# Re-timing the end of the slot-attention rounds: the last slot updates of batches 1–3, their transposes into the shared PSUM bank, the first expert norm and the Gelu table load

A Trainium2 kernel in raw Bass, reviewed for correctness before it was run.

## The reference

~~~python
import numpy as np
import jax
import jax.numpy as jnp
def _softmax(x, axis=-1):
    return jax.nn.softmax(x, axis=axis)
def _gelu(x):
    return jax.nn.gelu(x, approximate=True)
def _silu(x):
    return jax.nn.silu(x)
def _sigmoid(x):
    return jax.nn.sigmoid(x)
def _layernorm(x, axis=-1, eps=1e-05):
    m = jnp.mean(x, axis=axis, keepdims=True)
    v = jnp.var(x, axis=axis, keepdims=True)
    return (x - m) / jnp.sqrt(v + eps)
def _scatter_add(tgt, idx, src, axis=0):
    return tgt.at[idx].add(src)
def _segment_sum(src, seg, n):
    return jax.ops.segment_sum(src, seg, n)
kernel_name = 'mk_xattn_ffn_d1_seqx_r8_72af74'
def setup_inputs(seed: int=0):
    np.random.seed(seed)
    _w = jnp.asarray
    def _rec_inputs():
        import jax
        import jax.numpy as jnp
        _rk = jax.random.key(seed)
        x = -9.806e-05 + 1 * jax.random.normal(jax.random.fold_in(_rk, 1), (4, 512, 128), jnp.float32)
        _lenS = 512 - jax.random.randint(jax.random.fold_in(_rk, 7), (4,), 0, max(1, 512 // 4) + 1, jnp.int32)
        _lenS2 = 77 - jax.random.randint(jax.random.fold_in(_rk, 8), (4,), 0, max(1, 77 // 4) + 1, jnp.int32)
        _ctx_1024P = jax.random.normal(jax.random.fold_in(_rk, 11), (4, 16, 128), jnp.float32)
        _ctx_1024c = jax.random.dirichlet(jax.random.fold_in(_rk, 511), 0.3 * jnp.ones((16,), jnp.float32), (4, 77))
        _ctx_1024t = jnp.einsum('bsk,bkd->bsd', _ctx_1024c, _ctx_1024P)
        _ctx_1024t = _ctx_1024t * jax.lax.rsqrt(jnp.mean(jnp.square(_ctx_1024t)) + 1e-12) * 0.953939
        ctx_1024 = -1.52775e-05 + 0.999936 * (_ctx_1024t + 0.3 * jax.random.normal(jax.random.fold_in(_rk, 611), (4, 77, 128), jnp.float32))
        return (x, ctx_1024)
    x, ctx_1024 = _rec_inputs()
    def _L0_xattn_setup():
        import jax, jax.numpy as jnp
        import numpy as np
        D = 128
        NUM_ITERS = 3
        EPS = 1e-06
        SCALE = D ** (-0.5)
        def rmsnorm(x, w, eps=EPS):
            return x * jax.lax.rsqrt(jnp.mean(x * x, axis=-1, keepdims=True) + eps) * w
        def gru_cell(x, h, wih, whh, bih, bhh):
            gx = x @ wih.T + bih
            gh = h @ whh.T + bhh
            xr, xz, xn = jnp.split(gx, 3, axis=-1)
            hr, hz, hn = jnp.split(gh, 3, axis=-1)
            r = jax.nn.sigmoid(xr + hr)
            z = jax.nn.sigmoid(xz + hz)
            n = jnp.tanh(xn + r * hn)
            return (1.0 - z) * n + z * h
        key = jax.random.key(seed)
        ks = jax.random.split(key, 8)
        B, K, M, d = (8, 64, 512, D)
        w_std = d ** (-0.5)
        return {'slots': jax.random.normal(ks[0], (B, K, d), jnp.float32), 'P': jax.random.normal(ks[1], (B, M, d), jnp.float32), 'Wq': jax.random.normal(ks[2], (d, d), jnp.float32) * w_std, 'Wk': jax.random.normal(ks[3], (d, d), jnp.float32) * w_std, 'Wv': jax.random.normal(ks[4], (d, d), jnp.float32) * w_std, 'gru_wih': jax.random.normal(ks[5], (3 * d, d), jnp.float32) * w_std, 'gru_whh': jax.random.normal(ks[6], (3 * d, d), jnp.float32) * w_std, 'gru_bih': jnp.zeros((3 * d,), jnp.float32), 'gru_bhh': jnp.zeros((3 * d,), jnp.float32), 'slot_norm_w': jnp.ones((d,), jnp.float32), 'input_norm_w': jnp.ones((d,), jnp.float32)}
    _L0_xattn_all = _L0_xattn_setup()
    _L0_xattn_in = {k: v for k, v in _L0_xattn_all.items() if k in ('Wq', 'Wk', 'Wv', 'gru_wih', 'gru_whh', 'gru_bih', 'gru_bhh', 'slot_norm_w', 'input_norm_w')}
    del _L0_xattn_all
    def _L0_ffn_setup():
        import jax, jax.numpy as jnp
        import numpy as np
        TOP_K = 2
        def _gelu(x):
            return jax.nn.gelu(x, approximate=False)
        key = jax.random.key(seed)
        ks = jax.random.split(key, 6)
        B, S, D, F, E = (2, 256, 128, 256, 8)
        sc_g = 1.0 / np.sqrt(D)
        def xav(k, shape, fan_in, fan_out):
            lim = np.sqrt(6.0 / (fan_in + fan_out))
            return jax.random.uniform(k, shape, jnp.float32, -lim, lim)
        return {'x': jax.random.normal(ks[0], (B, S, D), jnp.float32), 'Wg': xav(ks[1], (D, E), D, E), 'Wu': xav(ks[2], (E, D, F), D, F), 'Wd': xav(ks[3], (E, F, D), F, D), 'W1': xav(ks[4], (D, F), D, F), 'W2': xav(ks[5], (F, D), F, D)}
    _L0_ffn_all = _L0_ffn_setup()
    _L0_ffn_in = {k: v for k, v in _L0_ffn_all.items() if k in ('Wg', 'Wu', 'Wd', 'W1', 'W2')}
    del _L0_ffn_all
    return {'x': x, 'ctx_1024': ctx_1024, 'L0_xattn_Wq': _L0_xattn_in['Wq'], 'L0_xattn_Wk': _L0_xattn_in['Wk'], 'L0_xattn_Wv': _L0_xattn_in['Wv'], 'L0_xattn_gru_wih': _L0_xattn_in['gru_wih'], 'L0_xattn_gru_whh': _L0_xattn_in['gru_whh'], 'L0_xattn_gru_bih': _L0_xattn_in['gru_bih'], 'L0_xattn_gru_bhh': _L0_xattn_in['gru_bhh'], 'L0_xattn_slot_norm_w': _L0_xattn_in['slot_norm_w'], 'L0_xattn_input_norm_w': _L0_xattn_in['input_norm_w'], 'L0_ffn_Wg': _L0_ffn_in['Wg'], 'L0_ffn_Wu': _L0_ffn_in['Wu'], 'L0_ffn_Wd': _L0_ffn_in['Wd'], 'L0_ffn_W1': _L0_ffn_in['W1'], 'L0_ffn_W2': _L0_ffn_in['W2']}
def reference(x, ctx_1024, L0_xattn_Wq, L0_xattn_Wk, L0_xattn_Wv, L0_xattn_gru_wih, L0_xattn_gru_whh, L0_xattn_gru_bih, L0_xattn_gru_bhh, L0_xattn_slot_norm_w, L0_xattn_input_norm_w, L0_ffn_Wg, L0_ffn_Wu, L0_ffn_Wd, L0_ffn_W1, L0_ffn_W2):
    import jax
    import jax.numpy as jnp
    def _L0_xattn_ref(slots, P, Wq, Wk, Wv, gru_wih, gru_whh, gru_bih, gru_bhh, slot_norm_w, input_norm_w):
        import jax, jax.numpy as jnp
        import numpy as np
        D = 128
        NUM_ITERS = 3
        EPS = 1e-06
        SCALE = D ** (-0.5)
        def rmsnorm(x, w, eps=EPS):
            return x * jax.lax.rsqrt(jnp.mean(x * x, axis=-1, keepdims=True) + eps) * w
        def gru_cell(x, h, wih, whh, bih, bhh):
            gx = x @ wih.T + bih
            gh = h @ whh.T + bhh
            xr, xz, xn = jnp.split(gx, 3, axis=-1)
            hr, hz, hn = jnp.split(gh, 3, axis=-1)
            r = jax.nn.sigmoid(xr + hr)
            z = jax.nn.sigmoid(xz + hz)
            n = jnp.tanh(xn + r * hn)
            return (1.0 - z) * n + z * h
        Pn = rmsnorm(P, input_norm_w)
        k_proj = Pn @ Wk.T
        v_proj = Pn @ Wv.T
        for _ in range(NUM_ITERS):
            sn = rmsnorm(slots, slot_norm_w)
            q_proj = sn @ Wq.T
            scores = jnp.einsum('bkd,bmd->bkm', q_proj, k_proj) * SCALE
            attn = jax.nn.softmax(scores, axis=-2)
            attn = attn / (jnp.sum(attn, axis=-1, keepdims=True) + EPS)
            updates = jnp.einsum('bkm,bmd->bkd', attn, v_proj)
            slots = gru_cell(updates, slots, gru_wih, gru_whh, gru_bih, gru_bhh)
        return slots
    def _L0_ffn_ref(x, Wg, Wu, Wd, W1, W2):
        import jax, jax.numpy as jnp
        import numpy as np
        TOP_K = 2
        def _gelu(x):
            return jax.nn.gelu(x, approximate=False)
        B, S, D = x.shape
        E = Wu.shape[0]
        T = B * S
        xt = x.reshape(T, D)
        probs = jax.nn.softmax(xt @ Wg, axis=-1)
        topv, topi = jax.lax.top_k(probs, TOP_K)
        topv = topv / jnp.sum(topv, axis=-1, keepdims=True)
        cw = jnp.zeros((T, E), x.dtype).at[jnp.arange(T)[:, None], topi].set(topv)
        h = _gelu(jnp.einsum('td,edf->tef', xt, Wu))
        y = jnp.einsum('tef,efd->ted', h, Wd)
        moe = jnp.einsum('ted,te->td', y, cw)
        shared = _gelu(xt @ W1) @ W2
        return (shared + moe).reshape(B, S, D)
    x = x + _L0_xattn_ref(_layernorm(x, axis=-1), ctx_1024, L0_xattn_Wq, L0_xattn_Wk, L0_xattn_Wv, L0_xattn_gru_wih, L0_xattn_gru_whh, L0_xattn_gru_bih, L0_xattn_gru_bhh, L0_xattn_slot_norm_w, L0_xattn_input_norm_w)
    x = x + _L0_ffn_ref(_layernorm(x, axis=-1), L0_ffn_Wg, L0_ffn_Wu, L0_ffn_Wd, L0_ffn_W1, L0_ffn_W2)
    return x
_drawn_inputs = setup_inputs
def setup_inputs(seed=0):
    import zlib
    import numpy as np
    out = dict(_drawn_inputs(seed))
    spreads = {'L0_xattn_gru_bih': (0.0, 0.1),
     'L0_xattn_gru_bhh': (0.0, 0.1),
     'L0_xattn_slot_norm_w': (1.0, 0.2),
     'L0_xattn_input_norm_w': (1.0, 0.2)}
    factors = {}
    for name, (base, spread) in spreads.items():
        noise = np.random.default_rng([zlib.crc32(name.encode()), seed]).standard_normal(out[name].shape)
        drawn = base * np.exp(spread * noise) if base else spread * noise
        out[name] = jnp.asarray(drawn.astype(out[name].dtype))
    for name, factor in factors.items():
        out[name] = (out[name] * factor).astype(out[name].dtype)
    return out
~~~

## The kernel before

This version passed the check below.

Parts that the change does not touch are left out, as marked.

~~~python
import concourse.bass as bass
from concourse import mybir
from contextlib import ExitStack
def slot_attention_moe_kernel(nc: bass.Bass, x, ctx_in, Wq, Wk, Wv, Wih, Whh, bih, bhh,
                              slot_w, input_w, Wg, Wu, Wd, W1, W2, out):
    fp32 = mybir.dt.float32
    f32r = mybir.dt.float32r
    ALU = mybir.AluOpType
    ACT = mybir.ActivationFunctionType
    AX = mybir.AxisListType
    B, S, D = x.shape
    M = ctx_in.shape[1]
    E, _, F = Wu.shape
    P = 128
    NT = S // P
    ROUNDS = 3
    STEPS = ROUNDS * B
    LAST = STEPS - B
    SCALE = float(D) ** -0.5
    RMS_EPS, SUM_EPS, LN_EPS = 1e-6, 1e-6, 1e-5
    FH = F // P
    NF = (E + 1) * FH
    NX = E * FH
    GATES = 3 * D
    NQ = 2 * NT
    WCOLS = 2 * NF * P
    WPART = WCOLS // LAST
    ROUTE = 9
    LAG = 4
    UPR, GR, HLR = 3, 3, 6
    VLOW = [0, 1, 3, 6, 9, 13, 16]
    GLOW = [f for f in range(NF) if f not in VLOW]
    ctx = ExitStack()
    with ctx:
        def sb(name, shape, dt=fp32):
            return ctx.enter_context(nc.sbuf_tensor(name, shape, dt))
        def sem(name):
            return ctx.enter_context(nc.semaphore(name))
# ... lines 39 to 130 left out
        bank = [ctx.enter_context(nc.psum_tensor(f"bank{i}", [P, S], fp32)) for i in range(8)]
        SMALL, SCORE, RMSB, SUMB, RB, ZB, HNB, XNB = bank
        VALS = [bank[4], bank[5], bank[7], bank[4]]
        T, MID, Y = bank[1], bank[2], bank[7]
        UP = [bank[0], bank[3], bank[4]]
        CB = [bank[5], bank[6]]
# ... lines 137 to 194 left out
        def _(pool):
# ... lines 196 to 209 left out
            def low_half(s, b):
                pool.wait_ge(hi_ready, s + 1)
                nc.gpsimd.tensor_tensor(in_lo[:, b * S:(b + 1) * S], h_t[:, b, :],
                                        in_hi[:, b * S:(b + 1) * S].bitcast(fp32), ALU.subtract).then_inc(lo_ready, 1)
            def body(k, b, lo):
                on = lambda first, last: lo is None or first <= lo <= last
                if on(-2, STEPS - 3):
# ... lines 217 to 243 left out
            ln_pow(B, 0)
            def difference(s):
                pool.wait_ge(n_act, s + 1)
                pool.wait_ge(zd_ready, s)
                b = s % B
                nc.gpsimd.tensor_tensor(diff[:], h_t[:, b, :], nn[:, b % 2, :], ALU.subtract).then_inc(diff_ready, 1)
            difference(STEPS - 2)
            def chunk(c, static):
                for f in GLOW:
                    if f == 8 and static == 0:
# ... lines 254 to 264 left out
        def _(act):
# ... lines 266 to 276 left out
            def first_slots(b):
                act.wait_ge(ln_turned, b + 1)
                nc.scalar.activation(h_t[:, b, :], bank[6 + b % 2][:], ACT.Copy).then_inc(ln_copied, 1)
            def square(s, b, lo):
                if lo is None or lo >= B:
                    act.wait_ge(h_ready, s - B + 1)
# ... lines 283 to 294 left out
            def body(k, b, lo, fill=lambda: None):
                on = lambda first, last: lo is None or first <= lo <= last
                if on(0, STEPS - 1):
                    act.wait_ge(attn_ready, k + 1)
# ... lines 299 to 302 left out
                    nc.scalar.activation(expo[:, p, :], score[:, p, :], ACT.Exp, bias=nmax[:, p:p + 1],
                                         scale=ctx_rms[:, (b + 1) % B:(b + 1) % B + 1],
                                         accum_out=esum[:, p:p + 1]).then_inc(exp_ready, 1)
                if on(-2, STEPS - 3):
                    high_half((b + 2) % B)
                fill()
                if on(1, STEPS - 1):
                    candidate(k - 1, (b - 1) % 2)
                if on(0, STEPS - 1):
                    if on(1, STEPS - 1):
                        act.wait_ge(rn_ready, k)
                    act.wait_ge(hn_done, k + 1)
                    nc.scalar.activation(hn[:], HNB[:], ACT.Identity, scale=0.5, bias=half_b[:, 2:3]).then_inc(hn_act, 1)
                    act.wait_ge(r_done, k + 1)
                    nc.scalar.activation(tr[:], RB[:], ACT.Tanh, scale=0.5, bias=half_b[:, 0:1]).then_inc(r_act, 1)
                    act.wait_ge(z_done, k + 1)
                    nc.scalar.activation(tz[:, b % 2, :], ZB[:], ACT.Tanh, scale=0.5, bias=half_b[:, 1:2]).then_inc(z_act, 1)
                if on(-2, STEPS - 3):
                    act.wait_ge(rms_spread, k + 3)
                    nc.scalar.activation(rms_b[:], RMSB[0:M, :], ACT.Copy).then_inc(rms_copied, 1)
                if on(0, STEPS - 4):
                    square(k + 3, (b + 3) % B, None if lo is None else lo + 3)
            def context_sums():
                act.wait_ge(in_ctx, 16)
                for b in range(B):
                    nc.scalar.activation(ctx_sq[:, b * D:(b + 1) * D], ctx_tok[:, b, :], ACT.Square,
                                         accum_out=ctx_ss[:, b:b + 1]).then_inc(ctx_squared, 1)
                first_slots(1)
                square(1, 1, 1)
            def first_values():
                act.wait_ge(pads_zeroed, 1)
# ... lines 334 to 342 left out
            square(0, 0, 0)
            body(-2, (-2) % B, -2, context_sums)
            act.wait_ge(gru_turned, 2)
            nc.scalar.activation(whh_hi[:], bank[5][:, 0:GATES], ACT.Copy).then_inc(whh_hi_ready, 1)
            act.wait_ge(valw_done, 1)
            nc.scalar.activation(val_w[:], bank[3][:, 0:GATES], ACT.Copy, scale=cols[:, 7:8]).then_inc(valw_ready, 1)
            act.wait_ge(ctx_rstd, 1)
            body(-1, (-1) % B, -1, first_values)
            vals_high(3)
            act.wait_ge(pads_zeroed, 2)
            act.wait_ge(bias_ready, 1)
            body(0, 0, 0, lambda: first_slots(3))
            with act.Fori(1, LAST - B + 2, B) as i:
                for j in range(B):
                    body(i + j, (1 + j) % B, None)
            def expert_input(b):
                act.wait_ge(ln_turned, B + b + 1)
                nc.scalar.activation(xn_t[:], MID[:], ACT.Copy).then_inc(ln_copied, 1)
                nc.scalar.activation(in_hi[:, bass.ds(b * S, S)], MID[:], ACT.Copy).then_inc(xn_hi_ready, 1)
            def first_input():
                nc.scalar.activation(warm[:], ones[:], ACT.Gelu)
                expert_input(0)
            for k in range(LAST + 1, STEPS - 1):
                body(k, k % B, k)
            body(STEPS - 1, (STEPS - 1) % B, STEPS - 1, first_input)
            def gap(b):
                act.wait_ge(gap_arg, b + 1)
                nc.scalar.activation(tgap[:], arg[:], ACT.Tanh).then_inc(gap_ready, 1)
            def hidden_high(c, f, wrapped):
                if f >= FH:
                    act.wait_ge(scaled, NX * c + f - FH + 1)
                if f >= HLR or wrapped:
                    act.wait_ge(down_done, NF * c + f - HLR + 1)
                if f == 0 and not wrapped:
                    act.wait_ge(xn_done, STEPS)
                src = gc if f >= FH else g
                nc.scalar.activation(g_hi[:, f % HLR, :], src[:, f % GR, :], ACT.Copy).then_inc(g_hi_ready, 1)
            def copy_y(c):
                act.wait_ge(down_done, NF * (c + 1))
                nc.scalar.activation(y_t, Y[:], ACT.Copy).then_inc(y_copied, 1)
            def chunk(c, static):
                for f in range(NF):
                    if f == 3 and static == 0:
                        gap(0)
                        candidate(STEPS - 1, (STEPS - 1) % 2)
                    if f == LAG and static != 0:
                        copy_y(c - 1)
                    if f == 9 and static != B - 1:
                        expert_input(c + 1)
                    if f == 15 and static != B - 1:
                        gap(c + 1)
                    if GR <= f < GR + FH:
                        act.wait_ge(v_lo_ready, len(VLOW) * c + f - GR + 1)
                    if f == 17 and static != B - 1:
                        act.wait_ge(cw_turned, c + 2)
                    act.wait_ge(up_done, NF * c + f + 1)
                    nc.scalar.activation(g[:, f % GR, :], UP[f % UPR][:], ACT.Gelu).then_inc(gelu_done, 1)
                    if f:
                        if f == 1 or f == 2:
                            act.wait_ge(gelu_done, NF * c + f)
                        hidden_high(c, f - 1, static != 0)
# ... lines 404 to 413 left out
        def _(dve):
# ... lines 415 to 422 left out
            nc.vector.tensor_copy(sel[:], sel_sum[:].unsqueeze(2).broadcast_to([2 * NQ, NQ, P])).then_inc(sel_ready, 1)
            def rows_at(b, j):
                return x_tok[:, bass.ds(b * NT + j, 1), :].rearrange("p o d -> p (o d)")
            def ln_spread(slot, b):
                for j in range(NT):
                    nc.vector.bn_stats(bn[:, slot, j, :], rows_at(b, j)).then_inc(ln_stats, 1)
            def ln_gather(slot):
                for j in range(NT):
                    nc.vector.bn_aggr(mv[:, slot, j, :], bn[:, slot, j, :]).then_inc(ln_mv, 1)
            def ln_args(n, slot):
                dve.wait_ge(ln_mv, NT * (n + 1))
                nc.vector.tensor_scalar(var_e[:, slot, :], mv[:, slot, :, 1], LN_EPS, None, ALU.add).then_inc(ln_var, 1)
            def ln_stat(n, slot, b):
                ln_spread(slot, b)
                dve.wait_ge(ln_stats, NT * (n + 1))
                ln_gather(slot)
                ln_args(n, slot)
            def normalise(n, slot, b, turned):
                dve.wait_ge(ln_rstd, n + 1)
                if turned is not None:
# ... lines 443 to 462 left out
            def vals_low(b):
# ... lines 464 to 466 left out
                nc.vector.scalar_tensor_tensor(vals_lo[0:M, b, :], VALS[b][0:M, 0:GATES], ctx_rms[:, b:b + 1],
                                               vals_hi[0:M, b, :].bitcast(fp32), ALU.mult, ALU.subtract).then_inc(vals_ready, 1)
            def reset(s):
                dve.wait_ge(r_act, s + 1)
                dve.wait_ge(hn_act, s + 1)
                nc.vector.scalar_tensor_tensor(rn[:], tr[:], 1.0, hn[:], ALU.add, ALU.mult).then_inc(rn_ready, 1)
            def argument(s):
                dve.wait_ge(xn_done, s + 1)
                dve.wait_ge(rn_ready, s + 1)
                nc.vector.tensor_tensor(pre[:], rn[:], XNB[:], ALU.add).then_inc(pre_ready, 1)
            def difference(s, b):
                dve.wait_ge(n_act, s + 1)
                nc.vector.tensor_tensor(diff[:], h_t[:, b, :], nn[:, b % 2, :], ALU.subtract).then_inc(diff_ready, 1)
            def scaled_difference(s, b):
                dve.wait_ge(diff_ready, s + 1)
                nc.vector.scalar_tensor_tensor(zd[:], tz[:, b % 2, :], 1.0, diff[:], ALU.add, ALU.mult).then_inc(zd_ready, 1)
            def new_slots(s, b):
                dve.wait_ge(zd_ready, s + 1)
                nc.vector.scalar_tensor_tensor(h_t[:, b, :], zd[:], 0.5, nn[:, b % 2, :],
                                               ALU.mult, ALU.add).then_inc(h_ready, 1)
# ... lines 487 to 492 left out
            def weights(s, p):
                nc.vector.scalar_tensor_tensor(attn[:], expo[:, p, :], rsum[:, p:p + 1], SUMB[0:M, :],
                                               ALU.mult, ALU.mult).then_inc(attn_ready, 1)
            def row_arguments():
                dve.wait_ge(ln_stats, NT * (B + 1))
                ln_gather(0)
                ln_args(B, 0)
            def body(k, b, lo, fills=()):
                on = lambda first, last: lo is None or first <= lo <= last
                fill = lambda i: fills[i]() if i < len(fills) and fills[i] else None
                if on(0, STEPS - 1):
                    dve.wait_ge(sum_spread, k + 1)
# ... lines 505 to 507 left out
                    weights(k, b % 2)
                if lo == -1:
                    dve.wait_ge(scores_done, 1)
                    dve.wait_ge(rms_copied, 1)
                if on(-1, STEPS - 2):
                    p = (b + 1) % 2
                    bn_ = (b + 1) % B
                    nc.vector.tensor_tensor_reduce(out=score[:, p, :], in0=SCORE[0:M, :], in1=rms_b[:], scale=1.0,
                                                   scalar=-3.0e38, op0=ALU.mult, op1=ALU.max,
                                                   accum_out=smax[:, p:p + 1]).then_inc(score_ready, 1)
                    if lo == -1:
                        dve.wait_ge(ctx_rstd, 1)
                    dve.wait_ge(score_ready, k + 2)
                    nc.vector.tensor_scalar(nmax[:, p:p + 1], smax[:, p:p + 1], ctx_rms[:, bn_:bn_ + 1], -1.0,
                                            ALU.mult, ALU.mult).then_inc(nmax_ready, 1)
                if lo == STEPS - 1:
                    row_arguments()
                if on(1, STEPS - 1):
                    reset(k - 1)
                fill(0)
                if on(-2, STEPS - 3):
                    dve.wait_ge(sq_summed, k + 3)
                    nc.vector.tensor_scalar(stat[:, 0:NT], SMALL[:, 0:NT], 1.0 / D, RMS_EPS,
                                            ALU.mult, ALU.add).then_inc(rms_arg, 1)
                if on(1, LAST):
                    if lo is None or lo == 1:
                        dve.wait_ge(in_ffn, 64)
                    part = bass.ds((k - 1) * WPART, WPART)
                    nc.vector.tensor_scalar(w_hi[:, part], w_ffn[:, part], 1.0, None, ALU.mult).then_inc(w_hi_ready, 1)
                if on(-1, STEPS - 2):
                    p = (b + 1) % 2
                    dve.wait_ge(exp_ready, k + 2)
                    nc.vector.reciprocal(rsum[:, p:p + 1], esum[:, p:p + 1]).then_inc(rsum_ready, 1)
                if on(0, STEPS - 1):
                    weights_low(k, b % 2, lo == 0)
                if on(1, STEPS - 1):
                    argument(k - 1)
                fill(1)
                if on(-1, STEPS - 2):
                    dve.wait_ge(attn_summed, k + 2)
                    nc.vector.tensor_scalar(stat[:, NT:NQ], SMALL[:, NT:NQ], SUM_EPS, None, ALU.add).then_inc(sum_arg, 1)
                    dve.wait_ge(sum_arg, k + 2)
                    nc.vector.reciprocal(fac[:, NT:NQ], stat[:, NT:NQ]).then_inc(sum_ready, 1)
                if on(-2, STEPS - 2):
                    if on(-2, STEPS - 3):
                        dve.wait_ge(rms_ready, k + 3)
                    if on(-1, STEPS - 2):
                        dve.wait_ge(sum_ready, k + 2)
                    else:
                        dve.wait_ge(fac_set, 1)
                    nc.vector.tensor_copy(fac_hl[:, 0:NQ], fac[:]).then_inc(fac_hi, 1)
                    dve.wait_ge(fac_hi, k + 3)
                    nc.vector.tensor_tensor(fac_hl[:, NQ:2 * NQ], fac[:], fac_hl[:, 0:NQ].bitcast(fp32),
                                            ALU.subtract).then_inc(fac_split, 1)
                if on(1, STEPS - 2):
                    difference(k - 1, (b - 1) % B)
                if on(-2, STEPS - 2):
                    dve.wait_ge(fac_turned, k + 3)
                    nc.vector.tensor_copy(fac_row[:], SMALL[0:2 * NQ, P:2 * P]).then_inc(row_ready, 1)
                if on(1, STEPS - 2):
                    scaled_difference(k - 1, (b - 1) % B)
                    new_slots(k - 1, (b - 1) % B)
                fill(2)
            def context_means():
                normalise(1, 1, 1, None)
                dve.wait_ge(ctx_squared, B)
                nc.vector.tensor_scalar(ctx_ms[:], ctx_ss[:], 1.0 / D, RMS_EPS, ALU.mult, ALU.add).then_inc(ctx_mean, 1)
            split_keys()
            body(-2, (-2) % B, -2, (None, context_means))
            dve.wait_ge(in_x[2], 16)
            ln_stat(2, 0, 2)
            def second_norm():
                dve.wait_ge(whh_hi_ready, 1)
                nc.vector.tensor_tensor(whh_lo[:], bank[5][:, 0:GATES], whh_hi[:].bitcast(fp32),
                                        ALU.subtract).then_inc(whh_ready, 1)
                normalise(2, 0, 2, 1)
            def first_values():
                nc.vector.tensor_tensor(half_b[:, 0:2], cols[:, 0:2], cols[:, 3:5], ALU.add).then_inc(bias_sum, 1)
                nc.vector.tensor_copy(half_b[:, 2:3], cols[:, 5:6]).then_inc(bias_sum, 1)
                dve.wait_ge(in_x[3], 16)
                ln_spread(1, 3)
                vals_low(0)
                dve.wait_ge(bias_sum, 2)
                nc.vector.tensor_scalar(half_b[:], half_b[:], 0.5, None, ALU.mult).then_inc(bias_ready, 1)
            def last_norm():
                vals_low(3)
                normalise(3, 1, 3, 2)
            body(-1, (-1) % B, -1, (second_norm, first_values))
            dve.wait_ge(ln_stats, NT * B)
            ln_gather(1)
            vals_low(1)
            ln_args(3, 1)
            vals_low(2)
            body(0, 0, 0, (last_norm,))
            with dve.Fori(1, LAST - B + 2, B) as i:
                for j in range(B):
                    body(i + j, (1 + j) % B, None)
            def residual(b, turned=T):
                dve.wait_ge(h_turned, b + 1)
                nc.vector.tensor_tensor(x_tok[:, b * NT:(b + 1) * NT, :], x_tok[:, b * NT:(b + 1) * NT, :],
                                        turned[:].rearrange("p (j d) -> p j d", d=D), ALU.add).then_inc(x1_ready, 1)
            def input_low(b):
                dve.wait_ge(xn_hi_ready, b + 1)
# ... lines 611 to 613 left out
            def compare_logits(b):
                own = lg[:].unsqueeze(3).broadcast_to([P, NT, E, E])
                other = lg[:].unsqueeze(2).broadcast_to([P, NT, E, E])
                dve.wait_ge(logits_done, b + 1)
                nc.vector.tensor_copy(lg[:], T[:, 0:NT * E].rearrange("p (j e) -> p j e", e=E)).then_inc(route, 1)
                dve.wait_ge(route, ROUTE * b + 1)
                nc.vector.tensor_tensor(eq[:], other, own, ALU.is_equal).then_inc(route, 1)
                nc.vector.tensor_tensor(gt[:], other, own, ALU.is_gt).then_inc(route, 1)
            def break_ties(b):
                flat = lambda t: t[:].rearrange("p j e f -> p j (e f)")
                dve.wait_ge(route, ROUTE * b + 2)
                nc.vector.tensor_tensor(flat(tie), flat(eq), earlier[:].rearrange("p e f -> p (e f)").unsqueeze(1)
                                        .broadcast_to([P, NT, E * E]), ALU.mult).then_inc(route, 1)
                dve.wait_ge(route, ROUTE * b + 4)
                nc.vector.tensor_tensor(flat(ahead), flat(tie), flat(gt), ALU.add).then_inc(route, 1)
            def sum_of_two(b):
                dve.wait_ge(route, ROUTE * b + 5)
                nc.vector.reduce_sum(rank[:], ahead[:], AX.X).then_inc(route, 1)
                dve.wait_ge(route, ROUTE * b + 6)
                nc.vector.scalar_tensor_tensor(top[:], rank[:], 1.5, lg[:], ALU.is_lt, ALU.mult).then_inc(route, 1)
                nc.vector.tensor_scalar(half_top[:], rank[:], 1.5, 0.5, ALU.is_lt, ALU.mult).then_inc(route, 1)
                dve.wait_ge(route, ROUTE * b + 7)
                nc.vector.reduce_sum(pair[:], top[:], AX.X).then_inc(route, 1)
                dve.wait_ge(route, ROUTE * b + 9)
                nc.vector.scalar_tensor_tensor(arg[:], pair[:].unsqueeze(2).broadcast_to([P, NT, E]), -0.5, lg[:],
                                               ALU.mult, ALU.add).then_inc(gap_arg, 1)
            def weigh_experts(b, first):
# ... lines 641 to 644 left out
                    dve.wait_ge(cw_turned, b)
                nc.vector.tensor_copy(cw_hl[:, :, 0, :], cw[:]).then_inc(cw_chain, 1)
                dve.wait_ge(cw_chain, 2 * b + 2)
                nc.vector.tensor_tensor(cw_hl[:, :, 1, :], cw[:], cw_hl[:, :, 0, :].bitcast(fp32),
                                        ALU.subtract).then_inc(cw_split, 1)
            def weight_rows(b):
                dve.wait_ge(cw_turned, b + 1)
                nc.vector.tensor_scalar(cw_row[:, bass.ds(b * S, S)], MID[0:2 * E, :], 1.0, None,
                                        ALU.mult).then_inc(cwrow_ready, 1)
            def row_statistics():
                dve.wait_ge(x1_ready, 1)
                ln_spread(0, 0)
            for k in range(LAST + 1, STEPS - 2):
                body(k, k % B, k)
            body(STEPS - 2, (STEPS - 2) % B, STEPS - 2, (lambda: residual(0, MID), row_statistics))
            body(STEPS - 1, (STEPS - 1) % B, STEPS - 1, (lambda: normalise(B, 0, 0, 3), lambda: residual(1)))
            input_low(0)
            dve.wait_ge(x1_ready, 2)
            ln_spread(0, 1)
            dve.wait_ge(mask_ready, 1)
            compare_logits(0)
            break_ties(0)
            sum_of_two(0)
            reset(STEPS - 1)
            weigh_experts(0, True)
            argument(STEPS - 1)
            weight_rows(0)
            def store(c):
                dve.wait_ge(y_turned, c + 1)
                own = bass.ds(c * NT, NT)
                nc.vector.tensor_tensor(y_out[:, own, :], x_tok[:, own, :], T[:].rearrange("p (j d) -> p j d", d=D),
                                        ALU.add).then_inc(y_added, 1)
            def low_half(c, f):
                dve.wait_ge(g_hi_ready, NF * c + f + 1)
                src = gc if f >= FH else g
                nc.vector.tensor_tensor(g_lo[:, f % HLR, :], src[:, f % GR, :], g_hi[:, f % HLR, :].bitcast(fp32),
                                        ALU.subtract).then_inc(v_lo_ready, 1)
            def between(c, f, static):
                last, prepare = STEPS - 1, static != B - 1
                if static == 0:
                    if f == 3:
                        scaled_difference(last - 1, (last - 1) % B)
                    if f == 5:
                        new_slots(last - 1, (last - 1) % B)
                    if f == 7:
                        residual(2)
                    if f == 10:
                        scaled_difference(last, last % B)
                    if f == 14:
                        new_slots(last, last % B)
                    if f == 17:
                        residual(3)
                else:
                    if f == 5:
                        store(c - 1)
                    if prepare and f in (0, 3):
                        if f == 0:
                            dve.wait_ge(x1_ready, B)
                        for j in range(NT // 2) if f == 0 else range(NT // 2, NT):
                            nc.vector.bn_stats(bn[:, 0, j, :], rows_at(c + 1, j)).then_inc(ln_stats, 1)
                if not prepare:
                    return
                if f == 4:
                    ln_gather(0)
                    ln_args(B + c + 1, 0)
                if f == 6:
                    normalise(B + c + 1, 0, c + 1, B + c + 1)
                if f == 9:
                    input_low(c + 1)
                if f == 11:
                    compare_logits(c + 1)
                if f == 12:
                    break_ties(c + 1)
                if f == 13:
                    sum_of_two(c + 1)
                if f == 15:
                    weigh_experts(c + 1, False)
            def chunk(c, static):
                for f in range(NF):
                    if f >= FH:
                        e = (f - FH) // FH
                        if f == 4 and static != B - 1:
                            dve.wait_ge(ln_stats, NT * (B + c + 2))
                        if f % FH == 0:
                            dve.wait_ge(cw_spread, E * c + e + 1)
                        if f < FH + GR:
                            if static != 0:
                                prior = NF - GR + f % GR
                                if prior in VLOW:
                                    dve.wait_ge(v_lo_ready, len(VLOW) * (c - 1) + VLOW.index(prior) + 1)
                                else:
                                    dve.wait_ge(g_lo_ready, len(GLOW) * (c - 1) + GLOW.index(prior) + 1)
                        elif f - GR in VLOW:
                            dve.wait_ge(v_lo_ready, len(VLOW) * c + VLOW.index(f - GR) + 1)
                        else:
                            dve.wait_ge(g_lo_ready, len(GLOW) * c + GLOW.index(f - GR) + 1)
                        dve.wait_ge(gelu_done, NF * c + f + 1)
# ... lines 742 to 752 left out
        def _(pe):
# ... lines 754 to 791 left out
            idle(bank[7], 4)
            def body(k, b, lo, fills=()):
                on = lambda first, last: lo is None or first <= lo <= last
                fill = lambda i: fills[i]() if i < len(fills) and fills[i] else None
# ... lines 796 to 864 left out
                if on(0, STEPS - 1):
                    if on(1, STEPS - 1):
                        pe.wait_ge(pre_ready, k)
                    if lo == 0:
                        pe.wait_ge(ln_copied, B)
                    context(XNB, 2, True).then_inc(xn_done, 1)
# ... lines 871 to 880 left out
            def fourth_slots():
                pe.wait_ge(vals_ready, 3)
                turn_norm(3, 1, bank[7])
            body(-2, (-2) % B, -2, (None, lambda: idle(bank[7], 4), lambda: turn_norm(1, 1, bank[7])))
            turn_gru(1)
            pe.wait_ge(in_wv, 16)
            pe.wait_ge(wih_ready, 1)
            nc.tensor.matmul(bank[3][:, 0:GATES], wv_nat[:], wih_t[:], start=True, stop=True).then_inc(valw_done, 1)
            idle(bank[4], 4)
            body(-1, (-1) % B, -1, (first_values, lambda: turn_norm(2, 0, bank[6]), fourth_values))
            pe.wait_ge(vals_ready, 2)
            pe.wait_ge(ln_copied, 3)
            body(0, 0, 0, (None, fourth_slots))
            with pe.Fori(1, LAST - B + 2, B) as i:
                for j in range(B):
                    body(i + j, (1 + j) % B, None)
            def turn_h(b, dst=T):
                pe.wait_ge(h_ready, STEPS - B + b + 1)
                if b == 0:
                    pe.wait_ge(rms_copied, STEPS)
                elif b == 1:
                    pe.wait_ge(score_ready, STEPS)
                elif b == 2:
                    pe.wait_ge(route, 1)
                else:
                    pe.wait_ge(route, ROUTE + 1)
                for j in range(NT):
                    last = nc.tensor.transpose(dst[:, j * P:(j + 1) * P], h_t[:, b, j * P:(j + 1) * P], ident[:])
                last.then_inc(h_turned, 1)
            def logits(b):
                pe.wait_ge(xn_hi_ready, b + 1)
                for j in range(NT):
                    last = nc.tensor.matmul(T[:, j * E:(j + 1) * E], xn_t[:, j * P:(j + 1) * P], wg_sb[:],
                                            start=True, stop=True)
                last.then_inc(logits_done, 1)
            def turn_weights(b):
                pe.wait_ge(cw_split, b + 1)
                for j in range(NT):
                    last = nc.tensor.transpose(MID[0:2 * E, j * P:(j + 1) * P],
                                               cw_hl[:, j, :, :].rearrange("p a e -> p (a e)").bitcast(fp32), ident[:])
                last.then_inc(cw_turned, 1)
            def up(c, f, first):
                own = bass.ds(c * S, S)
                n = slice(f * P, (f + 1) * P)
                if f == 0:
                    pe.wait_ge(xn_lo_ready, c + 1)
                if f >= FH and f % FH == 0:
                    e = f // FH - 1
                    if e == 0:
                        if not first:
                            pe.wait_ge(cwrow_ready, c + 1)
                            pe.wait_ge(scaled, NX * c)
                    else:
                        if e >= 2 or not first:
                            pe.wait_ge(scaled, NX * c + FH * (e - 1))
                if f >= UPR or not first:
                    pe.wait_ge(gelu_done, NF * c + f - UPR + 1)
                split_mm(UP[f % UPR][:], w_hi[:, n], w_lo[:, n], in_hi[:, own], in_lo[:, own]).then_inc(up_done, 1)
                if f >= FH and f % FH == 0 and not (first and f <= 2 * FH):
                    spread_weights(c, f // FH - 1)
            def spread_weights(c, e):
                nc.tensor.matmul(CB[e % 2][:], sel[:, e, :], cw_row[:, bass.ds(c * S, S)],
                                 start=True, stop=True).then_inc(cw_spread, 1)
            def down(c, f, static):
                if f in VLOW:
                    pe.wait_ge(v_lo_ready, len(VLOW) * c + VLOW.index(f) + 1)
                else:
                    pe.wait_ge(g_lo_ready, len(GLOW) * c + GLOW.index(f) + 1)
                if f == 0 and static != 0:
                    pe.wait_ge(y_copied, c)
                n = slice((NF + f) * P, (NF + f + 1) * P)
# ... lines 952 to 958 left out
            def chunk(c, static):
                ahead_too = static != B - 1
                for f in range(NF):
                    if f + LAG < NF:
                        up(c, f + LAG, static == 0)
                    elif ahead_too:
                        up(c + 1, f + LAG - NF, False)
                    if f == 0 and static == 0:
                        pe.wait_ge(cwrow_ready, 1)
                        pe.wait_ge(z_act, STEPS)
                        pe.wait_ge(hn_act, STEPS)
                        spread_weights(0, 0)
                        spread_weights(0, 1)
                        pe.wait_ge(pre_ready, STEPS)
                    down(c, f, static)
                    if f == 1 and static != 0:
                        turn_y(c - 1)
                    if f == 4 and static == 0:
                        turn_h(2)
                    if f == 5 and ahead_too:
                        turn_norm(B + c + 1, 0, MID)
                    if f == 8 and ahead_too:
                        if static == 0:
                            pe.wait_ge(x1_ready, 3)
                        else:
                            pe.wait_ge(y_added, c)
                        logits(c + 1)
                    if f == 14 and static == 0:
                        turn_h(3)
                    if f == 13 and ahead_too:
                        turn_weights(c + 1)
            for k in range(LAST + 1, STEPS - 2):
                body(k, k % B, k)
            turn_h(0, MID)
            body(STEPS - 2, (STEPS - 2) % B, STEPS - 2)
            def first_norm():
                turn_h(1)
                pe.wait_ge(x1_ready, 1)
                turn_norm(B, 0, MID)
            def first_logits():
                pe.wait_ge(in_wg, 16)
                pe.wait_ge(x1_ready, 2)
                logits(0)
            body(STEPS - 1, (STEPS - 1) % B, STEPS - 1, (None, first_norm, first_logits))
            pe.wait_ge(w_lo_ready, LAST)
            up(0, 0, True)
            up(0, 1, True)
            pe.wait_ge(r_act, STEPS)
            up(0, 2, True)
            up(0, 3, True)
            turn_weights(0)
            chunk(0, 0)
            with pe.Fori(1, B - 1) as c:
                chunk(c, None)
            chunk(B - 1, B - 1)
            turn_y(B - 1)
_INS = ['x', 'ctx_1024', 'L0_xattn_Wq', 'L0_xattn_Wk', 'L0_xattn_Wv', 'L0_xattn_gru_wih', 'L0_xattn_gru_whh',
        'L0_xattn_gru_bih', 'L0_xattn_gru_bhh', 'L0_xattn_slot_norm_w', 'L0_xattn_input_norm_w',
        'L0_ffn_Wg', 'L0_ffn_Wu', 'L0_ffn_Wd', 'L0_ffn_W1', 'L0_ffn_W2']
_OUTS = [((4, 512, 128), 'float32')]
def kernel(**inputs):
# ... lines 1020 to 1025 left out
    for name in _INS:
        a = _np.ascontiguousarray(inputs[name])
        arrays[f"in_{name}_dram"] = a
        args.append(nc.dram_tensor(f"in_{name}_dram", a.shape, _mybir.dt.from_np(a.dtype), kind="ExternalInput").ap())
    for i, (shape, dtype) in enumerate(_OUTS):
        dt = _mybir.dt.from_np(_np.dtype(dtype))
        args.append(nc.dram_tensor(f"out_{i}_dram", shape, dt, kind="ExternalOutput").ap())
# ... lines 1033 to 1036 left out
~~~

## The change

The change shortens the path from the last attention step to the first expert chunk. Batch 1's slot update, transpose and residual leave steps 10 and 11 and move around the routing of chunk 0 and into that chunk, and batches 2 and 3 move later as well. The layer-norm arguments and the Gelu table load come one step earlier. Waits on the shared bank `T` follow its new order of users, and one new wait protects the double-buffered `tz`.

~~~diff
--- before.py
+++ after.py
@@ -314,8 +314,10 @@
                     act.wait_ge(hn_done, k + 1)
                     nc.scalar.activation(hn[:], HNB[:], ACT.Identity, scale=0.5, bias=half_b[:, 2:3]).then_inc(hn_act, 1)
                     act.wait_ge(r_done, k + 1)
                     nc.scalar.activation(tr[:], RB[:], ACT.Tanh, scale=0.5, bias=half_b[:, 0:1]).then_inc(r_act, 1)
+                    if lo == STEPS - 1:
+                        act.wait_ge(zd_ready, k - 1)
                     act.wait_ge(z_done, k + 1)
                     nc.scalar.activation(tz[:, b % 2, :], ZB[:], ACT.Tanh, scale=0.5, bias=half_b[:, 1:2]).then_inc(z_act, 1)
                 if on(-2, STEPS - 3):
                     act.wait_ge(rms_spread, k + 3)
@@ -358,14 +360,14 @@
             def expert_input(b):
                 act.wait_ge(ln_turned, B + b + 1)
                 nc.scalar.activation(xn_t[:], MID[:], ACT.Copy).then_inc(ln_copied, 1)
                 nc.scalar.activation(in_hi[:, bass.ds(b * S, S)], MID[:], ACT.Copy).then_inc(xn_hi_ready, 1)
-            def first_input():
+            def load_table():
                 nc.scalar.activation(warm[:], ones[:], ACT.Gelu)
-                expert_input(0)
-            for k in range(LAST + 1, STEPS - 1):
+            for k in range(LAST + 1, STEPS - 2):
                 body(k, k % B, k)
-            body(STEPS - 1, (STEPS - 1) % B, STEPS - 1, first_input)
+            body(STEPS - 2, (STEPS - 2) % B, STEPS - 2, load_table)
+            body(STEPS - 1, (STEPS - 1) % B, STEPS - 1, lambda: expert_input(0))
             def gap(b):
                 act.wait_ge(gap_arg, b + 1)
                 nc.scalar.activation(tgap[:], arg[:], ACT.Tanh).then_inc(gap_ready, 1)
             def hidden_high(c, f, wrapped):
@@ -519,11 +521,9 @@
                         dve.wait_ge(ctx_rstd, 1)
                     dve.wait_ge(score_ready, k + 2)
                     nc.vector.tensor_scalar(nmax[:, p:p + 1], smax[:, p:p + 1], ctx_rms[:, bn_:bn_ + 1], -1.0,
                                             ALU.mult, ALU.mult).then_inc(nmax_ready, 1)
-                if lo == STEPS - 1:
-                    row_arguments()
-                if on(1, STEPS - 1):
+                if on(1, STEPS - 2):
                     reset(k - 1)
                 fill(0)
                 if on(-2, STEPS - 3):
                     dve.wait_ge(sq_summed, k + 3)
@@ -539,8 +539,10 @@
                     dve.wait_ge(exp_ready, k + 2)
                     nc.vector.reciprocal(rsum[:, p:p + 1], esum[:, p:p + 1]).then_inc(rsum_ready, 1)
                 if on(0, STEPS - 1):
                     weights_low(k, b % 2, lo == 0)
+                if lo == STEPS - 1:
+                    reset(k - 1)
                 if on(1, STEPS - 1):
                     argument(k - 1)
                 fill(1)
                 if on(-1, STEPS - 2):
@@ -558,14 +560,18 @@
                     nc.vector.tensor_copy(fac_hl[:, 0:NQ], fac[:]).then_inc(fac_hi, 1)
                     dve.wait_ge(fac_hi, k + 3)
                     nc.vector.tensor_tensor(fac_hl[:, NQ:2 * NQ], fac[:], fac_hl[:, 0:NQ].bitcast(fp32),
                                             ALU.subtract).then_inc(fac_split, 1)
-                if on(1, STEPS - 2):
+                if lo == STEPS - 2:
+                    row_arguments()
+                elif on(1, STEPS - 3):
                     difference(k - 1, (b - 1) % B)
                 if on(-2, STEPS - 2):
                     dve.wait_ge(fac_turned, k + 3)
                     nc.vector.tensor_copy(fac_row[:], SMALL[0:2 * NQ, P:2 * P]).then_inc(row_ready, 1)
-                if on(1, STEPS - 2):
+                if lo == STEPS - 2:
+                    difference(k - 1, (b - 1) % B)
+                elif on(1, STEPS - 3):
                     scaled_difference(k - 1, (b - 1) % B)
                     new_slots(k - 1, (b - 1) % B)
                 fill(2)
             def context_means():
@@ -656,20 +662,20 @@
                 ln_spread(0, 0)
             for k in range(LAST + 1, STEPS - 2):
                 body(k, k % B, k)
             body(STEPS - 2, (STEPS - 2) % B, STEPS - 2, (lambda: residual(0, MID), row_statistics))
-            body(STEPS - 1, (STEPS - 1) % B, STEPS - 1, (lambda: normalise(B, 0, 0, 3), lambda: residual(1)))
+            body(STEPS - 1, (STEPS - 1) % B, STEPS - 1, (lambda: normalise(B, 0, 0, 3),))
             input_low(0)
-            dve.wait_ge(x1_ready, 2)
-            ln_spread(0, 1)
+            scaled_difference(STEPS - 3, (STEPS - 3) % B)
             dve.wait_ge(mask_ready, 1)
             compare_logits(0)
             break_ties(0)
             sum_of_two(0)
             reset(STEPS - 1)
             weigh_experts(0, True)
+            new_slots(STEPS - 3, (STEPS - 3) % B)
+            weight_rows(0)
             argument(STEPS - 1)
-            weight_rows(0)
             def store(c):
                 dve.wait_ge(y_turned, c + 1)
                 own = bass.ds(c * NT, NT)
                 nc.vector.tensor_tensor(y_out[:, own, :], x_tok[:, own, :], T[:].rearrange("p (j d) -> p j d", d=D),
@@ -681,30 +687,37 @@
                                         ALU.subtract).then_inc(v_lo_ready, 1)
             def between(c, f, static):
                 last, prepare = STEPS - 1, static != B - 1
                 if static == 0:
-                    if f == 3:
+                    if f == 2:
+                        residual(1)
+                    if f == 5:
                         scaled_difference(last - 1, (last - 1) % B)
-                    if f == 5:
+                    if f == 8:
                         new_slots(last - 1, (last - 1) % B)
-                    if f == 7:
-                        residual(2)
                     if f == 10:
                         scaled_difference(last, last % B)
                     if f == 14:
+                        residual(2)
+                    if f == 16:
                         new_slots(last, last % B)
                     if f == 17:
                         residual(3)
-                else:
-                    if f == 5:
-                        store(c - 1)
-                    if prepare and f in (0, 3):
-                        if f == 0:
-                            dve.wait_ge(x1_ready, B)
-                        for j in range(NT // 2) if f == 0 else range(NT // 2, NT):
-                            nc.vector.bn_stats(bn[:, 0, j, :], rows_at(c + 1, j)).then_inc(ln_stats, 1)
+                elif f == 5:
+                    store(c - 1)
                 if not prepare:
                     return
+                if f == 3 or (f == 0 and static != 0):
+                    if static == 0:
+                        dve.wait_ge(x1_ready, 2)
+                        tiles = range(NT)
+                    elif f == 0:
+                        dve.wait_ge(x1_ready, B)
+                        tiles = range(NT // 2)
+                    else:
+                        tiles = range(NT // 2, NT)
+                    for j in tiles:
+                        nc.vector.bn_stats(bn[:, 0, j, :], rows_at(c + 1, j)).then_inc(ln_stats, 1)
                 if f == 4:
                     ln_gather(0)
                     ln_args(B + c + 1, 0)
                 if f == 6:
@@ -898,13 +911,13 @@
                 pe.wait_ge(h_ready, STEPS - B + b + 1)
                 if b == 0:
                     pe.wait_ge(rms_copied, STEPS)
                 elif b == 1:
-                    pe.wait_ge(score_ready, STEPS)
+                    pe.wait_ge(route, 1)
                 elif b == 2:
-                    pe.wait_ge(route, 1)
+                    pe.wait_ge(route, ROUTE + 1)
                 else:
-                    pe.wait_ge(route, ROUTE + 1)
+                    pe.wait_ge(x1_ready, 3)
                 for j in range(NT):
                     last = nc.tensor.transpose(dst[:, j * P:(j + 1) * P], h_t[:, b, j * P:(j + 1) * P], ident[:])
                 last.then_inc(h_turned, 1)
             def logits(b):
@@ -972,33 +985,34 @@
                         pe.wait_ge(pre_ready, STEPS)
                     down(c, f, static)
                     if f == 1 and static != 0:
                         turn_y(c - 1)
-                    if f == 4 and static == 0:
+                    if f == 0 and static == 0:
+                        turn_h(1)
+                    if f == 10 and static == 0:
                         turn_h(2)
                     if f == 5 and ahead_too:
                         turn_norm(B + c + 1, 0, MID)
                     if f == 8 and ahead_too:
                         if static == 0:
-                            pe.wait_ge(x1_ready, 3)
+                            pe.wait_ge(x1_ready, 2)
                         else:
                             pe.wait_ge(y_added, c)
                         logits(c + 1)
-                    if f == 14 and static == 0:
+                    if f == 15 and static == 0:
                         turn_h(3)
                     if f == 13 and ahead_too:
                         turn_weights(c + 1)
             for k in range(LAST + 1, STEPS - 2):
                 body(k, k % B, k)
             turn_h(0, MID)
             body(STEPS - 2, (STEPS - 2) % B, STEPS - 2)
             def first_norm():
-                turn_h(1)
                 pe.wait_ge(x1_ready, 1)
                 turn_norm(B, 0, MID)
             def first_logits():
                 pe.wait_ge(in_wg, 16)
-                pe.wait_ge(x1_ready, 2)
+                pe.wait_ge(score_ready, STEPS)
                 logits(0)
             body(STEPS - 1, (STEPS - 1) % B, STEPS - 1, (None, first_norm, first_logits))
             pe.wait_ge(w_lo_ready, LAST)
             up(0, 0, True)
~~~

## The check

The check is the build for the chip, then a run in the instruction-level simulator with its race detector on. The run must end, and the outputs must be finite and agree with the reference within bounds. The ways it can end:

A. it passes
B. a data race: two accesses to the same memory (SBUF, PSUM or DRAM) that nothing orders, a PSUM bank conflict among them
C. a semaphore race: a wait that different increments can meet, or an increment or clear that is not ordered with a wait and can change what the wait sees
D. deadlock or hang: instructions wait on each other for ever, whether the build finds the cycle, the simulator stops, or the run times out
E. NaN or inf turns up in an output or on the way
F. wrong values: finite, but they differ from the reference by more than the check allows
G. a read of memory that was never written or still holds another tile's data, or an access out of bounds
H. the build refuses the kernel: no space, an operand or instruction that the hardware rules do not allow, or a check of the builder such as low-precision accumulation
I. the chip stops the program with an error

## The review, before the run

Constants: STEPS=12, LAST=8, B=4, NF=18, ROUTE=9, LAG=4. Hidden lines are taken as unchanged.

**Bank `T` (= SCORE).** The new PE order is logits(0), turn_h(1), logits(1), turn_h(2), turn_h(3), turn_y(0).
- logits(0) waits `score_ready, STEPS`. That semaphore gets 12 increments (bodies -1 to 10), so the last SCORE read is over.
- turn_h(1) waits `route, 1`, the copy into `lg`.
- logits(1) waits `x1_ready, 2`, the end of residual(1).
- turn_h(2) waits `route, ROUTE + 1` = 10, the first increment of compare_logits(1).
- turn_h(3) waits `x1_ready, 3`, the end of residual(2).
- residual(3) stays at f=17, so turn_y(0) meets the same condition as before.
- `h_turned` still counts 0, 1, 2, 3.

**`MID`.** The order is turn_h(0), residual(0), turn_norm(4), expert_input(0), turn_weights(0), weight_rows(0). turn_norm(5) comes after PE's `cwrow_ready, 1` wait. Safe.

**`tz`.** scaled_difference(9) reads slot 1 after body 11. ACT's step-11 write goes to that slot, behind `zd_ready, k - 1` = 10. The tenth increment is scaled_difference(9).
- This wait could hang only if DVE needed later ACT work first. input_low(0) needs `xn_hi_ready` 1, which comes from `fill()` earlier in ACT body 11.
- reset(10) needs `r_act` and `hn_act` 11, from ACT body 10. No cycle.

**`nn`.** candidate(11) rewrites slot 1, which new_slots(9) reads. argument(11), whose result candidate(11) consumes, now stands after new_slots(9) on the in-order DVE. The steady-state loop has the same order. Safe.

**`diff`, `zd`.** difference(9) makes `diff_ready` 10. Pool's difference(10) waits `zd_ready` 10 and difference(11) waits 11. DVE runs scaled(9), new(9), scaled(10) at f=5, new(10) at f=8, scaled(11) at f=10, new(11) at f=16. `zd` is never overwritten early, and the two engines' `diff_ready` increments are ordered.

**Counts.** reset covers 0–9 in bodies 1–10, then 10 in body 11, then 11. The Fori bodies (`lo is None`) still take `elif on(1, STEPS - 3)`. `ln_stats` is 16, then 20 in body 10, then 24 at f=3, matching the f=4 wait. row_arguments follows row_statistics in the same body.

**Start of chunk 0.** weigh_experts(0) needs gap(0), which precedes candidate(11) at ACT f=3. weight_rows(0), now before argument(11), needs turn_weights(0), which needs up(0,3) and so `gelu_done` 1. ACT f=0 to 2 does not need `pre_ready` 12. No cycle.

**Chunk 0 meetings of PE and DVE**
- DVE f=2 (residual(1)) needs PE turn_h(1), which follows down(0,0) and so low_half(0,0). The low half must be issued before DVE's f=2 `between`. Its call is hidden. A lag of one gives f=1, which is safe; a lag of two placed after `between` would hang. A lag of one fits best, since VLOW ends at 16 and that half would fall at f=17.
- PE f=10 (turn_h(2)) waits on DVE f=11. That needs logits(1) from PE f=8, up(0,11) from PE f=7 and `h_ready` 11 from f=8. All are earlier.
- DVE f=14 needs PE f=10. PE f=13 needs weigh_experts(1) at DVE f=15.
- DVE f=17 needs turn_h(3) at PE f=15. That needs `h_ready` 12 (f=16), `x1_ready` 3 (f=14), and g_lo(15), whose g_hi(15) is made at ACT f=16. up(1,2), which needs gc(17) and cwrow 2, is only at PE f=16. No cycle.

**`bn`, `mv`, `var_e` slot 0.** They are rewritten at f=3 and f=4, after normalise(4), which waited `ln_rstd` 5, and after input_low(0), whose wait for `xn_hi_ready` 1 follows `ln_scaled` 5 and so covers normalise(4)'s own reads of `mv`. Safe.

**Gelu preload.** It follows the last Exp in ACT body 10 and changes no data.

**Numerics and shapes.** The operations are the same, only moved. No new tile or dtype appears.

The least trusted place is residual(1) at DVE f=2 against the hidden position of low_half(0,0). Next come possible overlays among the omitted SBUF allocations.

A 0.89, B 0.04, C 0.01, D 0.04, E 0.003, F 0.01, G 0.003, H 0.003, I 0.001.

Forecast: A

## The result

The version passed the check.

## An earlier try

An earlier version of this change failed with a data race:

~~~text
RaceCondition: Single-core race (core 0)
READ(work) without proper synchronization with prior op WRITE(work) which is Activation instruction #140, but this READ is only synchronized with Activation instructions through #139.
Prior Instruction I-536 : ACT Activation wait:S[pre_ready]>=12 out=[dt.float32@work_set+4608:[[5120, 128], [1, 512]]] in=[dt.float32@pre_set:[[512, 128], [1, 512]], dt.float32@cols_set+2:[[8, 128], [1, 1]], 1, 0] func=ActivationFunctionType.Tanh  update:S[n_act]++1
Current Instruction I-1424 : DVE TensorScalarPtr wait:S[zd_ready]>=10 out=[dt.float32@h_t_set+512:[[2048, 128], [1, 512]]] in=[dt.float32@zd_set:[[512, 128], [1, 512]], 0.5, dt.float32@work_set+4608:[[5120, 128], [1, 512]]] op0=AluOpType.mult reverse0=False op1=AluOpType.add reverse1=False apply_transpose=False is_tensor_scalar_addr=False is_scalar_tensor_tensor=True is_tensor_tensor_scan=False negate_second_output=False  update:S[h_ready]++1
~~~

From that version to this one:

~~~diff
--- before.py
+++ after.py
@@ -666,21 +666,21 @@
             body(STEPS - 1, (STEPS - 1) % B, STEPS - 1, (lambda: normalise(B, 0, 0, 3),))
             input_low(0)
             scaled_difference(STEPS - 3, (STEPS - 3) % B)
             dve.wait_ge(mask_ready, 1)
             compare_logits(0)
             break_ties(0)
             sum_of_two(0)
             reset(STEPS - 1)
             weigh_experts(0, True)
+            new_slots(STEPS - 3, (STEPS - 3) % B)
+            weight_rows(0)
             argument(STEPS - 1)
-            weight_rows(0)
-            new_slots(STEPS - 3, (STEPS - 3) % B)
             def store(c):
                 dve.wait_ge(y_turned, c + 1)
                 own = bass.ds(c * NT, NT)
                 nc.vector.tensor_tensor(y_out[:, own, :], x_tok[:, own, :], T[:].rearrange("p (j d) -> p j d", d=D),
                                         ALU.add).then_inc(y_added, 1)
             def low_half(c, f):
                 dve.wait_ge(g_hi_ready, NF * c + f + 1)
                 src = gc if f >= FH else g
                 nc.vector.tensor_tensor(g_lo[:, f % HLR, :], src[:, f % GR, :], g_hi[:, f % HLR, :].bitcast(fp32),
~~~

## Which parts matter

Each of these was run through the same check:

- the change without its part at lines 685 to 707 (from `if f == 3:`) of the kernel before: deadlocked ("DeadlockException: Deadlock detected! / simulate(): machine quiescent with 19 timeline(s) still parked — deadlock: /   core 0 I-1438: parked on SemWait { wait: SyncWait { sync_type: semaphore, id: 148, ant_name: Some("ln_stats"), wait_mode: sem_ge_imm, wait_value: Some(24), wait_reg: None }, receive_overhead_ns: 11 }")
- the change without its part at lines 902 to 982 (from `pe.wait_ge(score_ready, STEPS)`) of the kernel before: deadlocked ("DeadlockException: Deadlock detected! / simulate(): machine quiescent with 21 timeline(s) still parked — deadlock: /   core 0 I-1433: parked on SemWait { wait: SyncWait { sync_type: semaphore, id: 194, ant_name: Some("h_turned"), wait_mode: sem_ge_imm, wait_value: Some(2), wait_reg: None }, receive_overhead_ns: 7 }")
- the change without its part at lines 986 to 1000 (from `if f == 14 and static == 0:`) of the kernel before: deadlocked ("DeadlockException: Deadlock detected! / simulate(): machine quiescent with 10 timeline(s) still parked — deadlock: /   core 0 I-1387: parked on SemWait { wait: SyncWait { sync_type: semaphore, id: 196, ant_name: Some("xn_hi_ready"), wait_mode: sem_ge_imm, wait_value: Some(1), wait_reg: None }, receive_overhead_ns: 7 }")

## Why

**`nn` slot 1.** `new_slots(STEPS - 3, ...)` is step 9 and reads `nn[:, b % 2, :]` with b = 1. ACT's candidate(11) rewrites that slot after `pre_ready` 12, which `argument(STEPS - 1)` gives. In this version `new_slots` stands ahead of `argument` on the same DVE stream, so the permission to overwrite comes after the read.

The earlier try had `argument(STEPS - 1)`, then `weight_rows(0)`, then `new_slots`. Its race report shows the slip: a Tanh waiting `S[pre_ready]>=12` writes `work_set+4608`, and a DVE read waiting `S[zd_ready]>=10` takes the same bytes. The diff to this version only moves those lines, so the run settles the cause.

**Batch 1's transpose leaving `first_norm`.** Without the part from line 986, `first_norm` still begins with `turn_h(1)`.
- On DVE, `input_low(0)` waits `xn_hi_ready` 1 and stands ahead of `new_slots(9)`.
- On PE, the old `turn_h(1)` waits `h_ready` 10, which `new_slots(9)` gives, and stands ahead of `turn_norm(B, 0, MID)`.
- ACT's `expert_input(0)` needs that norm before it can raise `xn_hi_ready`.

The cycle closes, and the report shows the wait on `xn_hi_ready` 1 parked.

**The new `turn_h(1)` in chunk 0.** Without the part from line 902, no `turn_h(1)` remains. DVE's `residual(1)` at f=2 waits `h_turned` 2. The next slot transpose on PE is `turn_h(2)` at f=4, which needs `h_ready` 11. That comes from `new_slots(10)` at DVE f=8, behind the parked residual. The report names `h_turned` at 2.

**The statistics of batch 1.** `ln_spread(0, 1)` is gone from before the chunk, so `between` must issue four `bn_stats` at f=3. The count goes 16, 20, 24, and chunk 0 at f=4 waits `NT * (B + c + 2)` = 24. Without the part from line 685 it stays at 20. The next increments are in chunk 1, behind the wait on the same engine. The report names `ln_stats` at 24.

**Bank `T`.** Its users now run in the order logits(0), turn_h(1), logits(1), turn_h(2), turn_h(3). Each write waits for the reader of the one before:
- logits(0) waits `score_ready, STEPS`;
- turn_h(1) waits `route, 1`;
- logits(1) waits `x1_ready, 2`;
- turn_h(2) waits `route, ROUTE + 1`, which is 10, because the three routing helpers add 3 + 2 + 4 = 9 per batch;
- turn_h(3) waits `x1_ready, 3`.

Dropping any single one of these waits was not run.

**`tz` slot 1.** `scaled_difference(9)` now reads it after DVE's body 11. ACT's step-11 Tanh writes the same slot behind `act.wait_ge(zd_ready, k - 1)`, which is 10, the increment of that very read. In the printed code nothing else orders that write behind the read; the PE lines that raise `z_done` are omitted. Leaving the wait out was not run.

**Not settled.** The call of `low_half` is in omitted lines. The pass shows only that `low_half(0, 0)` is reached before `residual(1)` can block DVE, not by what margin. No run removes the ACT parts, and no run shows whether the new order is faster.

## On a chip

The simulator pass does not show that the earlier Gelu load saves time: the Trainium skill's "ScalarE: Activation LUTs" gives about 2.7 µs for every switch to a different table set, and the step-11 Tanh calls follow the preload. Whether Tanh shares the Gelu set is stated by nothing shown. Agreement with the reference on silicon also remains to be measured.

## The review in hindsight

The review was right, and the step that decided it was the `nn` entry: "argument(11), whose result candidate(11) consumes, now stands after new_slots(9) on the in-order DVE." The earlier try failed exactly where those two stood the other way round.

The count "16, then 20 in body 10, then 24 at f=3" agrees with the run that parked on `ln_stats` 24. The place it trusted least, `residual(1)` at DVE f=2 against `low_half(0, 0)`, depended on omitted lines and held.

The `T` and `MID` entries give the new order correctly. The `T` entry covers the removal of `turn_h(1)` from `first_norm` only as a matter of bank order. The review does not say that leaving it there would close a cycle through `xn_hi_ready`, as the third left-out run shows.

## What to carry to other kernels

When a read of a double-buffered tile is delayed, find the instruction whose increment lets the next writer in, and check that it still stands after the read in its engine's stream; swapping `argument` and `new_slots` was the whole difference between a race and a pass. When a producer moves across engines' phases, move its consumer, its waits and its share of every running count together: each of the three partial versions here deadlocked. For every moved wait, list what the waiting engine still owes the others behind it.
